# A change to a kernel

A Trainium2 kernel in raw Bass. Each change is traced through the code before it is run; then its result is given, and at the end why.

## The inputs

From the reference program:

~~~python
kernel_name = 'mk_xattn_seq_d4_seqx_r8_2d69d7'
~~~

The reference program's inputs, by name, type and shape:

~~~text
x: float32 [4, 512, 128]
ctx_1024: float32 [4, 154, 128]
itok_BxS2_4_31999: int32 [4, 154]
ctxb_2048x64: float32 [4, 154, 64]
L0_xattn_A: float32 [64, 64]
L0_xattn_Bmat: float32 [128, 64]
L0_xattn_Cmat: float32 [64, 128]
L0_xattn_W_in: float32 [128, 128]
L0_xattn_b_in: float32 [128]
L0_xattn_W_qkv: float32 [384, 128]
L0_xattn_b_qkv: float32 [384]
L0_xattn_W_o: float32 [128, 128]
L0_xattn_b_o: float32 [128]
L0_xattn_W_prog: float32 [128, 64]
L0_xattn_b_prog: float32 [128]
L0_xattn_g1: float32 [128]
L0_xattn_beta1: float32 [128]
L0_xattn_g2: float32 [128]
L0_xattn_beta2: float32 [128]
L1_xattn_W_qkv: float32 [384, 128]
L1_xattn_b_qkv: float32 [384]
L1_xattn_W_o: float32 [128, 128]
L1_xattn_b_o: float32 [128]
L1_xattn_ln_gamma: float32 [128]
L1_xattn_ln_beta: float32 [128]
L2_xattn_ln1_g: float32 [128]
L2_xattn_ln1_b: float32 [128]
L2_xattn_w_qkv: float32 [384, 128]
L2_xattn_w_prj1: float32 [128, 128]
L2_xattn_b_prj1: float32 [128]
L2_xattn_ln2_g: float32 [128]
L2_xattn_ln2_b: float32 [128]
L2_xattn_w_q: float32 [128, 128]
L2_xattn_w_kv: float32 [256, 128]
L2_xattn_w_prj2: float32 [128, 128]
L2_xattn_b_prj2: float32 [128]
L2_xattn_ln3_g: float32 [128]
L2_xattn_ln3_b: float32 [128]
L2_xattn_w_fc1: float32 [512, 128]
L2_xattn_b_fc1: float32 [512]
L2_xattn_w_fc2: float32 [128, 512]
L2_xattn_b_fc2: float32 [128]
L3_xattn_ln_g: float32 [128]
L3_xattn_ln_b: float32 [128]
L3_xattn_wq: float32 [128, 1024]
L3_xattn_bq: float32 [1024]
L3_xattn_wkv: float32 [128, 2048]
L3_xattn_bkv: float32 [2048]
L3_xattn_wo: float32 [1024, 128]
L3_xattn_bo: float32 [128]
~~~

## The kernel

This version passes the check below. Parts that the changes do not touch are left out, as marked.

~~~python
from contextlib import ExitStack
import numpy as np
import concourse.bass as bass
from concourse import mybir
F32 = mybir.dt.float32
BF16 = mybir.dt.bfloat16
ACT = mybir.ActivationFunctionType
ALU = mybir.AluOpType
AXX = mybir.AxisListType.X
B, T, D = 4, 512, 128
KV, KP = 154, 160
KL = KV - 128
C = 128
NCH = T // C
TOK = B * C
S = 64
HID = 512
EPS = 1e-5
HS3 = 64
# ... lines 20 to 22 left out
KPART = (0, 1, 2, 0, 1, 0)
NCOMBO = len(QPART)
class Layer:
    def __init__(self, name, heads, hd, own_keys=False, causal=False):
        self.name, self.heads, self.hd = name, heads, hd
        self.own_keys, self.causal = own_keys, causal
        self.packs = heads // 4
        self.wide = hd == HS3
        self.per_tile = 1 if hd == 16 else 2
    def leftover(self, c):
        return not self.own_keys and not (self.causal and c == 0)
    def units(self, c):
        out = [("left", 0, 0)] if self.leftover(c) else []
        blocks = range(c + 1) if self.own_keys else range(1)
        return out + [("full", p, k) for p in range(self.packs) for k in blocks]
# ... lines 38 to 41 left out
    def keys(self, c):
        if self.own_keys:
            return (c + 1) * C
        return KV if self.leftover(c) else C
# ... lines 46 to 53 left out
L0 = Layer("L0", 8, 16)
L1 = Layer("L1", 16, 8)
L2S = Layer("L2S", 16, 8, own_keys=True, causal=True)
L2X = Layer("L2X", 16, 8)
L3 = Layer("L3", 16, HS3, causal=True)
ORDER = [L0, L1, L2S, L2X, L3]
# ... lines 60 to 76 left out
    at, out = 0, {}
# ... lines 78 to 83 left out
        self.kind, self.args = kind, args
        self.g0, self.g1, self.mx, self.u, self.f, self.l, self.o = g0, g1, mx, u, f, l, o
        self.nm, self.sp, self.ld, self.ln, self.xd, self.fi, self.op = nm, sp, ld, ln, xd, fi, op
def make_plan():
    count = dict.fromkeys("g0 g1 mx u f l o nm sp ld ln xd fi op".split(), 0)
# ... lines 89 to 163 stand in the diff
        last_block = k == (c if layer.own_keys else 0)
# ... lines 165 to 243 stand in the diff
    ctx = ExitStack()
    def sb(name, shape, dt=F32):
        return ctx.enter_context(nc.sbuf_tensor(name, shape, dt))
    def sem(name):
        return ctx.enter_context(nc.semaphore(name))
    with ctx:
# ... lines 250 to 254 left out
        def P(name):
            for (at, _), t in zip(places, par):
                if name in at:
                    o, n = at[name]
                    return t[:, o:o + n]
            raise KeyError(name)
# ... lines 261 to 263 left out
        X = sb("residual", [128, NCH, B, D])
        Z = sb("normed", [128, B, D])
        XT = sb("normedT", [128, TOK])
        QF = sb("projected", [128, B * KP])
        SPL = sb("parts", [128, 3, B * KP], BF16)
        QS = sb("query_stack", [128, 2, 8, TOK], BF16)
# ... lines 270 to 279 stand in the diff
        early_at, n_early = columns(EARLY)
        EA = ARENA[:, 3 * T * B:3 * T * B + n_early]
        def early(name):
            o, n = early_at[name]
            return EA[:, o:o + n].rearrange("p (b n) -> p b n", b=B)
        VW = sb("values", [128, B * 16 * 16 + B * 4 * 128])
# ... lines 286 to 289 left out
        VAR = sb("values_arena", [128, B * 16 * 65])
        V0 = VAR[:, 0:B * 8 * 32].rearrange("p (b h n) -> p b h n", b=B, h=8)
        V0L = VAR[:, B * 8 * 32:2 * B * 8 * 32].rearrange("p (b k n) -> p b k n", b=B, k=2)
        VS = VAR[:, 0:B * NCH * 256].rearrange("p (b c h n) -> p b c h n", b=B, c=NCH, h=16)
        V3 = VAR[:, 0:B * 16 * 65].rearrange("p (b h n) -> p b h n", b=B, h=16)
        ZC = sb("normed_ctx", [128, B, KP])
        CT0, CT3 = VAR[:, 2 * B * 256:2 * B * 256 + B * KP].rearrange("p (b n) -> p b n", b=B), ZC
# ... lines 297 to 301 left out
        NMX = sb("negmax", [128, 2, 16])
        NMR = sb("negmax_rest", [128, 16])
        NM3 = sb("negmax_parts", [128, 2, 128], BF16)
        NMT = sb("negmaxT", [128, 2, 128], BF16)
        REC = sb("reciprocals", [128, 16])
        ST = sb("stats", [128, B, 6])
        MV = sb("mean_var", [128, B, 2])
        RS = sb("rstd", [128, 3, B])
        PM = sb("probs_sum", [128, B])
        SB = sb("scaled_bias", [128, 16])
        parts_dram = nc.dram_tensor("parts_dram", [3, 128, B * KP], BF16).ap()
        banks = [ctx.enter_context(nc.psum_tensor(f"bank{i}", [128, 512], F32)) for i in range(8)]
        MB, SBK, OB, G0, G1 = banks[0:2], banks[2:4], banks[4:6], banks[6], banks[7]
        early_in, consts_in, x_in = sem("early_loaded"), sem("consts_loaded"), sem("x_loaded")
        par_in = [sem(f"params_loaded{i}") for i in range(3)]
        stored, stacked, out_done = sem("parts_stored"), sem("stack_loaded"), sem("output_stored")
        g0_full, g0_free = sem("g0_full"), sem("g0_free")
        g1_full, g1_free = sem("g1_full"), sem("g1_free")
        mx_full, mx_free = sem("max_scores_full"), sem("max_scores_free")
        nm_ready = sem("negmax_ready")
        s_full, p_ready, pv_done, o_free = sem("scores_full"), sem("probs_ready"), sem("probs_used"), sem("attended_free")
        dve_step, pool_step = sem("dve_step"), sem("pool_step")
        var_ready, rstd_ready, z_ready = sem("var_ready"), sem("rstd_ready"), sem("z_ready")
        split_ready, operand_ready, fills, x_done = sem("split_ready"), sem("operand_ready"), sem("fills"), sem("x_done")
        bias_ready = sem("scaled_bias_ready")
        au_ready, silu_ready, y_ready, states_ready = sem("au_ready"), sem("silu_ready"), sem("y_ready"), sem("states_ready")
        def wait(eng, s, n):
            if n > 0:
                eng.wait_ge(s, n)
# ... lines 331 to 348 left out
        def _(sp):
# ... lines 350 to 352 left out
            sp.dma_start(con[:, :], consts_dram[:, :]).then_inc(consts_in, 16)
            for c in range(NCH):
# ... lines 355 to 368 stand in the diff
                        wait(sp, pv_done, last_use(layer))
                    for k in range(NCOMBO):
                        part = parts_dram[(QPART if what == "q" else KPART)[k], :, 0:n]
# ... lines 372 to 394 left out
        def _(pool):
            steps = [0]
            def link(ins):
                steps[0] += 1
                ins.then_inc(pool_step, 1)
                pool.wait_ge(pool_step, steps[0])
            def put(out, value):
                link(nc.gpsimd.memset(out, value))
            def last_put(out, value, n):
                nc.gpsimd.memset(out, value).then_inc(fills, 1)
                pool.wait_ge(fills, n)
            def ones_left(t, at, width, stride):
# ... lines 407 to 413 stand in the diff
                        put(QS[:, :, :, :].rearrange("p a g n -> p (a g n)").bitcast(F32), 0.0)
                        put(KAW[:, :], 0.0)
# ... lines 416 to 419 left out
                    elif name == "layer 1":
# ... lines 421 to 424 left out
                        for ones in ones_left(VAL, 8, 8, 32):
                            put(ones, 1.0)
# ... lines 427 to 448 stand in the diff
                        pool.wait_ge(fills, 1)
                    pool.wait_ge(var_ready, st.ln + 1)
                    nc.gpsimd.tensor_tensor(RS[0:p, 1, :], RS[0:p, 0, :], RS[0:p, 2, :], ALU.pow).then_inc(rstd_ready, 1)
        @block.tensor
        def _(pe):
            def mm(out, lhsT, rhs, start=True, stop=True):
                return nc.tensor.matmul(out, lhsT, rhs, start=start, stop=stop, skip_group_check=True)
# ... lines 456 to 461 left out
            for st in plan:
# ... lines 463 to 486 left out
                elif k == "own_values":
                    pe.wait_ge(g0_free, st.g0)
                    for b in range(B):
# ... lines 490 to 500 stand in the diff
                    parameters(f"{layer.name}wk")
                    src = operand(layer).rearrange("p b n -> p (b n)")
                    for half in range(2):
                        wait(pe, g1_free, st.g1 + half)
                        mm(G1[:, 0:2 * KP], P(f"{layer.name}wk"), src[:, half * 2 * KP:(half + 1) * 2 * KP]).then_inc(g1_full, 1)
# ... lines 506 to 519 stand in the diff
                        ins = mm(G0[:, b * D:(b + 1) * D], src[:, b, 0:128], w)
                    ins.then_inc(g0_full, 1)
                    pe.wait_ge(g0_free, st.g0 + 1)
                    n = layer.packs * layer.hd
                    for j in range(4):
                        wj = w.rearrange("p (k j d) -> p k j d", j=4, d=layer.hd)[:, :, j, :]
                        for b in range(B):
# ... lines 527 to 553 stand in the diff
                        o = (h - h0) * n
# ... lines 555 to 564 left out
                elif k == "negmaxT":
                    layer, b = st.args
                    pe.wait_ge(nm_ready, st.nm)
# ... lines 568 to 577 stand in the diff
                        for p in range(layer.packs):
# ... lines 579 to 586 left out
                    else:
                        for j in range(4):
# ... lines 589 to 592 left out
                            if layer.masked_block(c) == kb:
                                mm(out, K("identb"), K("maskT"), start=False, stop=False)
# ... lines 595 to 607 stand in the diff
                    if layer.own_keys:
# ... lines 609 to 682 left out
                elif k == "mlp2":
                    c = st.args[0]
                    pe.wait_ge(g1_free, st.g1)
# ... lines 686 to 697 stand in the diff
                                                  CTX3[:, (4 * half + t) * 128:(4 * half + t + 1) * 128], P("ident"))
                    ins.then_inc(g0_full, 1)
# ... lines 700 to 706 left out
        def _(act):
            def affine_copy(out, in_, bias=None, scale=1.0):
                if bias is None:
                    return nc.scalar.activation(out, in_, ACT.Copy, scale=scale)
                return nc.scalar.activation(out, in_, ACT.Identity, bias=bias, scale=scale)
            act.wait_ge(par_in[0], 16)
            act.wait_ge(par_in[1], 16)
            for st in plan:
                k = st.kind
                if k == "project":
# ... lines 717 to 724 left out
                    elif layer is L1:
                        act.wait_ge(bias_ready, 1)
                        bias = SB[:, 1:2]
# ... lines 728 to 739 stand in the diff
                    wait(act, g0_full, st.g0)
                    for half in range(2):
                        act.wait_ge(g1_full, st.g1 + half + 1)
# ... lines 743 to 763 stand in the diff
                        w = layer.packs * C
# ... lines 765 to 785 left out
                elif k == "scan":
                    for t in range(1, T):
                        c, col = divmod(t - 1, C)
                        act.wait_ge(y_ready, t)
                        nc.scalar.activation(ZT[0:S, t, :], MB[c % 2][0:S, col * B:(col + 1) * B], ACT.Silu)\
# ... lines 791 to 801 stand in the diff
            steps = [0]
            def link(ins):
                steps[0] += 1
                ins.then_inc(dve_step, 1)
                dve.wait_ge(dve_step, steps[0])
            def over_batches(row):
                return row.unsqueeze(1).broadcast_to([128, B, D])
# ... lines 809 to 821 left out
            for st in plan:
                k = st.kind
                if k == "ln":
                    what, c = st.args
                    p = 32 if what == "ctxl" else 128
                    src = X[:, c, :, :] if what == "x" else early(what)
# ... lines 828 to 833 stand in the diff
                    for b in range(B):
# ... lines 835 to 840 stand in the diff
                        ins = nc.vector.tensor_scalar(Z[0:p, b, :], src[0:p, b, :], MV[0:p, b, 0:1], RS[0:p, 1, b:b + 1],
# ... lines 842 to 858 left out
                elif k == "turn":
# ... lines 860 to 864 left out
                    else:
                        g, be = {L0: ("L0g1", "L0be1"), "u": ("L0g2", "L0be2"), L2S: ("L2g1", "L2b1"),
# ... lines 867 to 888 stand in the diff
                        .then_inc(g0_free, 1)
                    dve.wait_ge(g0_full, st.g0 + 2)
                    for j in range(4):
                        r = slice(32 * j, 32 * j + KL)
                        ins = nc.vector.tensor_copy(vl[r, :, :, 32 * j:32 * j + hd],
# ... lines 894 to 916 stand in the diff
                    nc.vector.tensor_reduce(NMX[:, b % 2, h0:h0 + n_h],
# ... lines 918 to 924 stand in the diff
                    split3([NM3[:, b % 2, 16 * s:16 * s + n] for s in range(3)], NMX[:, b % 2, 0:n], NMR[:, 0:n])\
                        .then_inc(nm_ready, 1)
                elif k == "attended1":
# ... lines 928 to 932 left out
                    nc.vector.tensor_tensor(CTK[:, b % 2, :].rearrange("p (h n) -> p h n", n=hd), w[:, :, 0:hd],
                                            REC[:, 0:n].unsqueeze(2).broadcast_to([128, n, hd]), ALU.mult).then_inc(g0_free, 1)
                elif k in ("back", "state_out", "mlp2"):
                    c = st.args[-1]
                    bias = {"state_out": "L0bprog", "mlp2": "bfc2"}.get(k) or f"{st.args[0].name}bo"
                    dve.wait_ge(g0_full, st.g0 + 1)
                    link(nc.vector.tensor_tensor(X[:, c, :, :], G0[:, :].rearrange("p (b n) -> p b n", b=B), X[:, c, :, :], ALU.add))
                    ins = nc.vector.tensor_tensor(X[:, c, :, :], X[:, c, :, :], over_batches(P(bias)), ALU.add)
                    ins.then_inc(g0_free, 1)
                    dve.wait_ge(g0_free, st.g0 + 1)
                    if not (k == "back" and st.args[0] is L1):
                        nc.vector.tensor_copy(REC[:, 0:1], MV[:, 0, 0:1]).then_inc(x_done, 1)
                elif k == "affine":
                    c = st.args[0]
                    dve.wait_ge(z_ready, st.ln)
                    link(nc.vector.tensor_tensor(X[:, c, :, :], Z[:, :, :], over_batches(P("L1g")), ALU.mult))
                    nc.vector.tensor_tensor(X[:, c, :, :], X[:, c, :, :], over_batches(P("L1b")), ALU.add).then_inc(x_done, 1)
# ... lines 950 to 960 left out
                                                ALU.add).then_inc(states_ready, 1)
# ... lines 962 to 968 stand in the diff
                    rec = REC[:, 4 * p:4 * p + 4]
                    link(nc.vector.reciprocal(rec, w[:, :, HS3]))
# ... lines 971 to 977 stand in the diff
                                            ALU.add).then_inc(g0_free, 1)
# ... lines 979 to 997 left out
    ctx = a["ctx_1024"]
# ... lines 999 to 1038 left out
        for n, cols in names:
# ... lines 1040 to 1047 left out
        for part in range(3):
            maxsel[16 * part + h, h] = 1
            leftsel[16 * part + h, h // 4, h % 4] = 1
    later = (r[None, :] > q[:, None])
    left = (r[:, None] % 32 > q[None, :])
# ... lines 1053 to 1064 left out
~~~

## The check

Each version is built for the chip and then run in the instruction-level simulator with its race detector on. The run must end, and the outputs must be finite and agree with the reference within bounds. A version can fail by a data race, a semaphore race, a deadlock, NaN or inf, wrong values, a read of memory that it has not written, or a refusal by the build. The simulator fills memory that was never written with NaN and refuses most reads of bytes that still belong to an earlier tile.

## Change 1, to the kernel above

~~~diff
--- before.py
+++ after.py
@@ -89,75 +89,89 @@
     plan = []
     ended = {}
     closed = [0]
+    needs = {}
+    fill_no = {}
+    todo, urgent = [], []
     def add(kind, *args, **events):
         plan.append(Step(kind, args, **count))
         for k, n in events.items():
             count[k] += n
-    def split(layer, what, i):
-        add("split", layer, what, i, sp=1, ld=layer.per_tile * NCOMBO)
-    def front(layer, i, c):
-        def norm():
-            if layer is not L1:
-                add("ln", "x", c, ln=1)
-        def project():
-            add("turn", layer, c, g0=1)
-            if layer is L3:
-                add("project3", c, g1=8)
-                return
-            add("project", layer, "q", g1=1)
-            split(layer, "q", i)
-            if layer.own_keys:
-                add("project", layer, "k", g1=1)
-                split(layer, "k", i)
-                add("own_values", c, g0=1)
-        return norm, project
-    def key_prep(layer):
-        if layer in (L0, L3):
-            add("operand", layer, op=1)
-        if layer is L3:
-            add("keys3", g1=16)
-        else:
+    def later(kind, *args, **events):
+        return lambda: add(kind, *args, **events)
+    def split(layer, what, i, fill):
+        add("split", layer, what, i, fill_no[fill], sp=1, ld=layer.per_tile * NCOMBO)
+    def norm(what, c):
+        return [later("ln", what, c), later("norm", what, c, ln=1)]
+    def project(layer, what, i, fill):
+        add("project", layer, what, g1=1)
+        split(layer, what, i, fill)
+        needs["stack", i] = count["ld"]
+    def own_values(i, c):
+        add("own_values", c, fill_no["own keys"], g0=1)
+        needs["values", i] = count["g0"]
+    def front(i):
+        layer, c = instances[i]
+        out = [] if layer is L1 else norm("x", c)
+        out.append(later("turn", layer, c, g0=1))
+        if layer is not L3:
+            out.append(lambda: project(layer, "q", i, "start"))
+        if layer.own_keys:
+            out += [lambda: project(layer, "k", i, "own keys"), lambda: own_values(i, c)]
+        return out
+    def project3(c, b):
+        def half(h):
+            add("project3", c, b, h, g1=1)
+            needs["queries", c, b] = count["g1"]
+        return [lambda: half(0), lambda: half(1)]
+    def key_prep(layer, fill):
+        def keys():
             add("keys", layer, g1=2)
-            split(layer, "k", 0)
-    def value_prep(layer):
-        add("values3" if layer is L3 else "values", layer, g0=12 if layer is L3 else 2)
-    def attention(layer, i, c, hooks):
+            split(layer, "k", 0, fill)
+            needs["keys", layer.name] = count["ld"]
+        return [keys]
+    def value_prep(layer, fill):
+        def values():
+            add("values", layer, fill_no[fill], g0=2)
+            needs["values", layer.name] = count["g0"]
+        return [values]
+    def keys3(t):
+        add("keys3", t, fill_no["layer 3"], g1=2)
+        needs["keys", L3.name] = count["g1"]
+    def values3(b, part):
+        add("values3", b, part, fill_no["layer 3"], g0=1)
+        needs["values", L3.name] = count["g0"]
+    def fill(name, pieces=1):
+        def piece(k):
+            add("fill", name, k, pieces, fi=int(k == pieces - 1))
+            fill_no[name] = count["fi"]
+        return [lambda k=k: piece(k) for k in range(pieces)]
+    def mlp(c):
+        return norm("x", c) + [later("turn", "mlp", c, g0=1), later("mlp1", c, g1=4), later("mlp2", c, g0=1, xd=1)]
+    def back(layer, c):
+        out = [later("back", layer, c, g0=1, xd=int(layer is not L1))]
+        if layer is L0:
+            out += norm("x", c) + [later("turn", "u", c, g0=1), later("u1", g1=1), later("u2", c, g0=1)]
+        if layer is L1:
+            out += norm("x", c) + [later("affine", c, xd=1)]
+        if layer is L2X:
+            out += mlp(c)
+        return out
+    def maxima(batch, at, n):
+        i, layer, c, b = batch
         n_banks = len(layer.max_banks(c))
-        units = layer.units(c)
-        def maxima(b, at, n):
-            lo, hi = n_banks * at // n, n_banks * (at + 1) // n
-            for m in range(lo, hi):
-                add("max", layer, i, c, b, m, mx=1)
-        maxima(0, 0, 1)
-        add("negmax", layer, i, 0, nm=1)
-        add("negmaxT", layer, 0, g1=1)
-        held = None
-        for b in range(B):
-            for k, unit in enumerate(units):
-                full = unit[0] == "full"
-                add("score", layer, i, c, b, unit, u=1, f=int(full), l=int(not full))
-                scored = plan[-1]
-                if held is not None:
-                    attend(layer, c, *held)
-                if b + 1 < B:
-                    maxima(b + 1, k, len(units))
-                if not layer.wide:
-                    if b and k == 1:
-                        add("attended1", layer, b - 1, closed[0], g0=1)
-                    if b and k == 2:
-                        add("attended2", layer, b - 1, g1=1)
-                held = (b, unit, scored)
-            if b + 1 < B:
-                add("negmax", layer, i, b + 1, nm=1)
-                add("negmaxT", layer, b + 1, g1=1)
-            for hook in hooks.get(b, []):
-                hook()
-        attend(layer, c, *held)
-        ended[i] = count["f"]
-        if not layer.wide:
-            add("attended1", layer, B - 1, closed[0], g0=1)
-            add("attended2", layer, B - 1, g1=1)
-    def attend(layer, c, b, unit, scored):
+        for m in range(n_banks * at // n, n_banks * (at + 1) // n):
+            if layer.wide:
+                loads, g1 = 0, max(needs["queries", c, b], needs["keys", L3.name])
+            else:
+                loads, g1 = max(needs["stack", i], 0 if layer.own_keys else needs["keys", layer.name]), 0
+            add("max", layer, i, c, b, m, loads, g1, mx=1)
+    def negmax(batch):
+        add("negmax", batch[1], batch[3], nm=1)
+    def negmaxT(batch):
+        add("negmaxT", batch[1], batch[3], g1=1)
+        needs["negmax"] = count["g1"]
+    def attend(batch, unit, scored):
+        i, layer, c, b = batch
         if unit[0] == "left":
             return
         _, p, k = unit
@@ -165,79 +179,119 @@
         last_pack = p == layer.packs - 1
         closes = last_block and (layer.wide or last_pack)
         opens = k == 0 and (layer.wide or p == 0)
-        add("attend", layer, c, b, p, k, scored, opens, last_block, o=int(closes))
+        values = needs["values", i if layer.own_keys else layer.name]
+        add("attend", layer, c, b, p, k, scored, opens, last_block, values, o=int(closes))
         if closes:
             closed[0] = scored.f + 1
         if layer.wide:
             add("weigh3", c, b, p, closed[0])
+            if p % 2:
+                urgent.append(later("turn3", b, p // 2, count["o"], g0=1))
             if last_pack:
-                for half in range(2):
-                    add("turn3", b, half, g0=1)
-                add("out3", c, b, g0=1, xd=1)
-    def fill(name):
-        add("fill", name, fi=1)
-    fill("start")
-    add("ln", "ctx", 0, ln=1)
-    add("ctx_turn", 0, g0=1)
-    add("ln", "ctxl", 0, ln=1)
-    add("ctx_turn", 1, g0=1)
-    key_prep(L0)
-    value_prep(L0)
-    def state_input(c):
-        add("ln", "x", c, ln=1)
-        add("turn", "u", c, g0=1)
-        add("u1", g1=1)
-        add("u2", c, g0=1)
+                urgent.append(later("out3", c, b, g0=1, xd=1))
+    def run(first, end, tasks):
+        batches = [(i, *instances[i], b) for i in range(first, end) for b in range(B)]
+        maxima(batches[0], 0, 1)
+        negmax(batches[0])
+        negmaxT(batches[0])
+        held = before = None
+        for n, batch in enumerate(batches):
+            i, layer, c, b = batch
+            following = batches[n + 1] if n + 1 < len(batches) else None
+            todo.extend(tasks(i, b))
+            units = layer.units(c)
+            n_units = len(units)
+            spread = max(1, n_units - 2)
+            turned = needs["negmax"]
+            for k, unit in enumerate(units):
+                turn_now = following and k == n_units - 1
+                if turn_now and n_units > 3:
+                    negmaxT(following)
+                add("score", layer, i, c, b, unit, turned, u=1, f=int(unit[0] == "full"), l=int(unit[0] == "left"))
+                scored = plan[-1]
+                if turn_now and n_units <= 3:
+                    negmaxT(following)
+                if held is not None:
+                    attend(*held)
+                held = (batch, unit, scored)
+                if following and k < spread:
+                    maxima(following, k, spread)
+                    if k == spread - 1:
+                        negmax(following)
+                if before and not before[1].wide:
+                    if k == 1:
+                        add("attended1", before[1], before[3], closed[0], g0=1)
+                    if k == 2:
+                        add("attended2", before[1], before[3], g1=1)
+                        if before[3] == B - 1:
+                            todo.extend(back(before[1], before[2]))
+                if urgent:
+                    urgent.pop(0)()
+                slots = (B - b) * n_units - k
+                for _ in range(min(len(todo), max(1, -(-len(todo) // slots))) if b or k else 0):
+                    todo.pop(0)()
+            if b == B - 1:
+                ended[i] = count["f"]
+            before = batch
+        attend(*held)
+        i, layer, c, b = before
+        if layer.wide:
+            while urgent:
+                urgent.pop(0)()
+        else:
+            add("attended1", layer, b, closed[0], g0=1)
+            add("attended2", layer, b, g1=1)
+            todo.extend(back(layer, c))
+    def flush():
+        while todo:
+            todo.pop(0)()
     instances = [(layer, c) for layer in ORDER for c in range(NCH)]
-    fronts = [front(layer, i, c) for i, (layer, c) in enumerate(instances)]
-    fronts[0][0]()
-    fronts[0][1]()
-    for i, (layer, c) in enumerate(instances):
-        hooks = {}
-        ahead = i + 1 < len(instances) and not (layer is L0 and c == NCH - 1) \
-            and not (layer is L2X and c == NCH - 1) and layer is not L3
-        if ahead:
-            hooks[0] = [fronts[i + 1][0]]
-            hooks[1] = [fronts[i + 1][1]]
+    at = {layer.name: NCH * n for n, layer in enumerate(ORDER)}
+    todo += fill("start")
+    for n, what in enumerate(("ctx", "ctxl")):
+        todo += norm(what, 0) + [later("ctx_turn", n, g0=1)]
+    todo.append(later("operand", L0, op=1))
+    todo += key_prep(L0, "start") + front(0) + value_prep(L0, "start")
+    flush()
+    def tasks0(i, b):
+        return front(i + 1) if b == 0 and i + 1 < NCH else []
+    run(0, NCH, tasks0)
+    todo += fill("layer 1") + key_prep(L1, "layer 1") + value_prep(L1, "layer 1")
+    flush()
+    add("scan")
+    for k in range(NCH):
+        add("state_out", k, g0=1, xd=1)
+    todo += front(at["L1"])
+    flush()
+    def tasks1(i, b):
+        layer, c = instances[i]
+        if b > 0:
+            return []
+        out = front(i + 1)
         if layer is L1 and c == 0:
-            hooks[3] = [lambda: fill("own keys")]
-            hooks[2] = [lambda: add("late_params")]
+            out += [later("late_params")] + fill("own keys", 6)
         if layer is L2S and c == 1:
-            hooks[2] = [lambda: key_prep(L2X)]
-            hooks[3] = [lambda: value_prep(L2X)]
+            out += key_prep(L2X, "layer 1") + value_prep(L2X, "layer 1")
         if layer is L2X and c == 0:
-            hooks[2] = [lambda: fill("layer 3")]
-            hooks[3] = [lambda: key_prep(L3)]
-        attention(layer, i, c, hooks)
-        if layer is not L3:
-            add("back", layer, c, g0=1, xd=int(layer is not L1))
-        if layer is L1:
-            add("ln", "x", c, ln=1)
-            add("affine", c, xd=1)
-        if layer is L0:
-            state_input(c)
-        if layer is L0 and c == NCH - 1:
-            fill("layer 1")
-            key_prep(L1)
-            value_prep(L1)
-            add("scan")
-            for k in range(NCH):
-                add("state_out", k, g0=1, xd=1)
-            fronts[i + 1][0]()
-            fronts[i + 1][1]()
-        if layer is L2X and c == NCH - 1:
-            fill("layer 3 left")
-            value_prep(L3)
-            for k in range(NCH):
-                add("ln", "x", k, ln=1)
-                add("turn", "mlp", k, g0=1)
-                add("mlp1", k, g1=4)
-                add("mlp2", k, g0=1, xd=1)
-            fronts[i + 1][0]()
-            fronts[i + 1][1]()
-        if layer is L3 and c < NCH - 1:
-            fronts[i + 1][0]()
-            fronts[i + 1][1]()
+            out += fill("layer 3", 6) + [later("operand", L3, op=1)]
+        if layer is L2X and c > 0:
+            steps3 = [lambda t=t: keys3(t) for t in range(8)] + \
+                [lambda b=b, part=part: values3(b, part) for b in range(B) for part in range(3)]
+            out += steps3[(c - 1)::NCH - 1]
+        return out
+    run(at["L1"], at["L3"], tasks1)
+    for b in range(B):
+        urgent += project3(0, b)
+    while urgent:
+        urgent.pop(0)()
+    def tasks3(i, b):
+        c = instances[i][1]
+        out = project3(c, B - 1) if b == 0 and c else []
+        if c + 1 < NCH:
+            out += front(i + 1) if b == 0 else project3(c + 1, b - 1)
+        return out
+    run(at["L3"], len(instances), tasks3)
+    flush()
     return plan, dict(count), ended
 def build(nc, x_dram, early_dram, params_dram, consts_dram, out_dram):
     plan, total, ended = make_plan()
@@ -270,10 +324,11 @@
         Q3 = QS[:, :, :, :].rearrange("p a g n -> p (a g n)").bitcast(F32).rearrange("p (g n) -> p g n", g=8)
         KAW = sb("key_stack", [128, 16 * B * KP // 2])
         KA = KAW[:, :].bitcast(BF16).rearrange("p (h n) -> p h n", h=16)
-        V3L = KAW[:, 0:B * 4 * 260].rearrange("p (b k n) -> p b k n", b=B, k=4)
-        ARENA = sb("own_key_stack", [128, 16 * B * T // 2])
-        KS = ARENA[:, :].bitcast(BF16).rearrange("p (c h n) -> p c h n", c=NCH, h=16)
+        ARENA = sb("own_key_stack", [128, 16 * B * T // 2 + 64])
+        KS = ARENA[:, 0:16 * B * T // 2].bitcast(BF16).rearrange("p (c h n) -> p c h n", c=NCH, h=16)
         K3 = ARENA[:, 0:16 * B * KP].rearrange("p (h n) -> p h n", h=16)
+        V3L = ARENA[:, 16 * B * KP:16 * (B * KP + 260)].rearrange("p (b k n) -> p b k n", b=B, k=4)
+        HT = ARENA[:, 16 * (B * KP + 260):16 * (B * KP + 260) + 4 * TOK].rearrange("p (j n) -> p j n", j=4)
         UT = ARENA[:, 0:T * B].rearrange("p (t b) -> p t b", b=B)
         ZT = ARENA[:, T * B:2 * T * B].rearrange("p (t b) -> p t b", b=B)
         SS = ARENA[:, 2 * T * B:3 * T * B].rearrange("p (b t) -> p b t", b=B)
@@ -355,14 +410,14 @@
                 sp.dma_start(X[:, c, :, :], x_dram[:, c * C:(c + 1) * C, :].rearrange("b t f -> t b f")).then_inc(x_in, 16)
             for st in plan:
                 if st.kind == "split":
-                    layer, what, i = st.args
+                    layer, what, i, filled = st.args
                     n = TOK if what == "q" or layer.own_keys else B * KP
                     rows = layer.hd
                     sp.wait_ge(split_ready, st.sp + 1)
                     wait(sp, stacked, 16 * st.ld)
                     sp.dma_start(parts_dram[:, :, 0:n].rearrange("s p n -> p s n"), SPL[:, :, 0:n]).then_inc(stored, 16)
                     sp.wait_ge(stored, 16 * (st.sp + 1))
-                    wait(sp, fills, st.fi)
+                    sp.wait_ge(fills, filled)
                     if what == "q":
                         wait(sp, pv_done, ended.get(i - 2, 0))
                     elif not layer.own_keys:
@@ -407,7 +462,8 @@
                 return [t[32 * j:32 * j + KL, :, :, j * stride + at:j * stride + at + width] for j in range(4)]
             for st in plan:
                 if st.kind == "fill":
-                    name, n = st.args[0], st.fi + 1
+                    name, piece, pieces = st.args
+                    n = st.fi + 1
                     if name == "start":
                         put(RS[:, 2, :], -0.5)
                         put(NM3[:, :, :], 0.0)
@@ -427,22 +483,27 @@
                         pool.wait_ge(g0_free, st.g0)
                         last_put(ZT[0:S, 0, :], 0.0, n)
                     elif name == "own keys":
-                        pool.wait_ge(g0_full, st.g0)
-                        pool.wait_ge(x_done, st.xd)
-                        pool.wait_ge(pv_done, st.f - 1)
-                        put(VS[:, :, :, :, 8:16].rearrange("p b c h n -> p (b c h) n"), 1.0)
-                        last_put(ARENA[:, :], 0.0, n)
+                        if piece == 0:
+                            pool.wait_ge(g0_full, st.g0)
+                            pool.wait_ge(x_done, st.xd)
+                            put(VS[:, :, :, :, 8:16].rearrange("p b c h n -> p (b c h) n"), 1.0)
+                        w = ARENA.shape[1] // pieces
+                        part = ARENA[:, piece * w:ARENA.shape[1] if piece == pieces - 1 else (piece + 1) * w]
+                        if piece < pieces - 1:
+                            put(part, 0.0)
+                        else:
+                            last_put(part, 0.0, n)
                     elif name == "layer 3":
-                        pool.wait_ge(pv_done, st.f - 3)
-                        put(V3[:, :, :, 64:65], 1.0)
-                        last_put(ARENA[:, 0:16 * B * KP], 0.0, n)
-                    elif name == "layer 3 left":
-                        pool.wait_ge(pv_done, st.f)
-                        put(V3L[:, :, :, :], 0.0)
-                        ones = ones_left(V3L, HS3, 1, 65)
-                        for o in ones[:-1]:
-                            put(o, 1.0)
-                        last_put(ones[-1], 1.0, n)
+                        if piece == 0:
+                            pool.wait_ge(pv_done, ended[3 * NCH - 1])
+                            put(V3[:, :, :, 64:65], 1.0)
+                        w = 16 * (B * KP + 260) // pieces
+                        put(ARENA[:, piece * w:16 * (B * KP + 260) if piece == pieces - 1 else (piece + 1) * w], 0.0)
+                        if piece == pieces - 1:
+                            ones = ones_left(V3L, HS3, 1, 65)
+                            for o in ones[:-1]:
+                                put(o, 1.0)
+                            last_put(ones[-1], 1.0, n)
                 elif st.kind == "ln":
                     p = 32 if st.args[0] == "ctxl" else 128
                     if st.ln == 0:
@@ -490,11 +551,14 @@
                         ins = mm(G0[:, b * D:(b + 1) * D], XT[:, b * C:(b + 1) * C], P("L2Swv"))
                     ins.then_inc(g0_full, 1)
                 elif k == "project3":
-                    pe.wait_ge(g0_free, st.g0)
+                    c, b, half = st.args
+                    pe.wait_ge(g0_free, st.g0)
+                    pe.wait_ge(g1_free, st.g1)
                     parameters("L3wq")
-                    for t in range(8):
-                        pe.wait_ge(g1_free, st.g1 + t)
-                        mm(G1[:, :], P("L3wq")[:, t * 128:(t + 1) * 128], XT[:, :]).then_inc(g1_full, 1)
+                    for t in range(4):
+                        w = (4 * half + t) * 128
+                        ins = mm(G1[:, t * C:(t + 1) * C], P("L3wq")[:, w:w + 128], XT[:, b * C:(b + 1) * C])
+                    ins.then_inc(g1_full, 1)
                 elif k == "keys":
                     layer = st.args[0]
                     wait(pe, operand_ready, st.op)
@@ -506,14 +570,13 @@
                 elif k == "keys3":
                     pe.wait_ge(operand_ready, st.op)
                     parameters("L3wk")
-                    src = CT3[:, :, :].rearrange("p b n -> p (b n)")
-                    for t in range(8):
-                        for half in range(2):
-                            pe.wait_ge(g1_free, st.g1 + 2 * t + half)
-                            mm(G1[:, 0:2 * KP], P("L3wk")[:, t * 128:(t + 1) * 128],
-                               src[:, half * 2 * KP:(half + 1) * 2 * KP]).then_inc(g1_full, 1)
+                    src, t = CT3[:, :, :].rearrange("p b n -> p (b n)"), st.args[0]
+                    for half in range(2):
+                        pe.wait_ge(g1_free, st.g1 + half)
+                        mm(G1[:, 0:2 * KP], P("L3wk")[:, t * 128:(t + 1) * 128],
+                           src[:, half * 2 * KP:(half + 1) * 2 * KP]).then_inc(g1_full, 1)
                 elif k == "values":
-                    layer = st.args[0]
+                    layer, _ = st.args
                     src, w = operand(layer), P(f"{layer.name}wv")
                     wait(pe, g0_free, st.g0)
                     for b in range(B):
@@ -527,27 +590,23 @@
                             ins = mm(G0[32 * j:32 * j + 32, b * n:(b + 1) * n], src[:, b, 128:KP], wj)
                     ins.then_inc(g0_full, 1)
                 elif k == "values3":
-                    g = st.g0
+                    b, part, _ = st.args
                     w = P("L3wv")
-                    for b in range(B):
-                        for half in range(2):
-                            pe.wait_ge(g0_free, g)
-                            mm(G0[:, :], CT3[:, b, 0:128], w[:, half * 512:(half + 1) * 512]).then_inc(g0_full, 1)
-                            g += 1
-                        pe.wait_ge(g0_free, g)
+                    pe.wait_ge(g0_free, st.g0)
+                    if part < 2:
+                        ins = mm(G0[:, :], CT3[:, b, 0:128], w[:, part * 512:(part + 1) * 512])
+                    else:
                         for j in range(4):
                             wj = w.rearrange("p (k j d) -> p k j d", j=4, d=HS3)[:, :, j, :]
                             ins = mm(G0[32 * j:32 * j + 32, 0:256], CT3[:, b, 128:KP], wj)
-                        ins.then_inc(g0_full, 1)
-                        g += 1
+                    ins.then_inc(g0_full, 1)
                 elif k == "max":
-                    layer, i, c, b, m = st.args
+                    layer, i, c, b, m, loads, g1 = st.args
                     h0, n_h = layer.max_banks(c)[m]
                     n = layer.keys(c)
-                    if b == 0 and m == 0:
-                        wait(pe, stacked, 16 * st.ld)
-                        wait(pe, g1_free, st.g1)
-                        wait(pe, fills, st.fi)
+                    if m == 0:
+                        wait(pe, stacked, 16 * loads)
+                        wait(pe, g1_free, g1)
                     wait(pe, mx_free, st.mx - 1)
                     bank = MB[st.mx % 2]
                     for h in range(h0, h0 + n_h):
@@ -568,10 +627,10 @@
                     pe.wait_ge(g1_free, st.g1)
                     mm(G1[:, 0:C], NM3[:, b % 2, :], K("identb")).then_inc(g1_full, 1)
                 elif k == "score":
-                    layer, i, c, b, unit = st.args
+                    layer, i, c, b, unit, turned = st.args
                     kind, p, kb = unit
                     if unit == layer.units(c)[0]:
-                        pe.wait_ge(g1_free, st.g1)
+                        pe.wait_ge(g1_free, turned)
                     wait(pe, p_ready, st.u - 1)
                     bank = SBK[st.u % 2]
                     if kind == "left":
@@ -595,13 +654,12 @@
                             ins = mm(out, K("maxsel")[:, h * 128:(h + 1) * 128], NMT[:, b % 2, :], start=False)
                     ins.then_inc(s_full, 1)
                 elif k == "attend":
-                    layer, c, b, p, kb, scored, opens, last = st.args
+                    layer, c, b, p, kb, scored, opens, last, values = st.args
                     pe.wait_ge(p_ready, scored.u + 1)
                     if opens:
                         wait(pe, o_free, st.o - 1)
                         if b == 0:
-                            pe.wait_ge(g0_free, st.g0)
-                            wait(pe, fills, st.fi)
+                            pe.wait_ge(g0_free, values)
                     bank = OB[st.o % 2]
                     left = layer.leftover(c)
                     pr, pl = PR[:, scored.f % 3, :], PL[:, (scored.l - 1) % 2, p * C:(p + 1) * C]
@@ -686,12 +744,12 @@
                     pe.wait_ge(g0_free, st.g0)
                     for b in range(B):
                         for j in range(4):
-                            ins = mm(G0[:, b * D:(b + 1) * D], Q3[:, 4 * (c % 2) + j, b * C:(b + 1) * C],
+                            ins = mm(G0[:, b * D:(b + 1) * D], HT[:, j, b * C:(b + 1) * C],
                                      P("fc2")[:, j * 128:(j + 1) * 128], start=j == 0, stop=j == 3)
                     ins.then_inc(g0_full, 1)
                 elif k == "turn3":
-                    b, half = st.args
-                    pe.wait_ge(o_free, st.o)
+                    b, half, packs = st.args
+                    pe.wait_ge(o_free, packs)
                     pe.wait_ge(g0_free, st.g0)
                     for t in range(4):
                         ins = nc.tensor.transpose(G0[:, t * C:(t + 1) * C],
@@ -728,12 +786,14 @@
                     affine_copy(QF[:, 0:TOK], G1[:, :], bias, float(layer.hd) ** -0.5 if what == "q" else 1.0)\
                         .then_inc(g1_free, 1)
                 elif k == "project3":
-                    act.wait_ge(pv_done, st.f)
-                    act.wait_ge(g0_full, st.g0)
+                    c, b, half = st.args
                     act.wait_ge(bias_ready, 2)
-                    for t in range(8):
-                        act.wait_ge(g1_full, st.g1 + t + 1)
-                        affine_copy(Q3[:, t, :], G1[:, :], SB[:, 2 + t:3 + t], HS3 ** -0.5).then_inc(g1_free, 1)
+                    act.wait_ge(g1_full, st.g1 + 1)
+                    for t in range(4):
+                        u = 4 * half + t
+                        ins = affine_copy(Q3[:, u, b * C:(b + 1) * C], G1[:, t * C:(t + 1) * C],
+                                          SB[:, 2 + u:3 + u], HS3 ** -0.5)
+                    ins.then_inc(g1_free, 1)
                 elif k == "keys":
                     layer = st.args[0]
                     wait(act, split_ready, st.sp)
@@ -743,21 +803,21 @@
                         affine_copy(QF[:, half * 2 * KP:(half + 1) * 2 * KP], G1[:, 0:2 * KP],
                                     None if layer is L2X else P(f"{layer.name}bk")).then_inc(g1_free, 1)
                 elif k == "keys3":
-                    act.wait_ge(fills, st.fi)
+                    t, filled = st.args
+                    act.wait_ge(fills, filled)
                     act.wait_ge(par_in[2], 16)
-                    for t in range(8):
-                        for half in range(2):
-                            act.wait_ge(g1_full, st.g1 + 2 * t + half + 1)
-                            cols = slice(half * 2 * KP, (half + 1) * 2 * KP)
-                            affine_copy(K3[0:64, 2 * t, cols], G1[0:64, 0:2 * KP], P("L3bk")[0:64, t:t + 1])
-                            affine_copy(K3[64:128, 2 * t + 1, cols], G1[64:128, 0:2 * KP], P("L3bk")[64:128, t:t + 1])\
-                                .then_inc(g1_free, 1)
+                    for half in range(2):
+                        act.wait_ge(g1_full, st.g1 + half + 1)
+                        cols = slice(half * 2 * KP, (half + 1) * 2 * KP)
+                        affine_copy(K3[0:64, 2 * t, cols], G1[0:64, 0:2 * KP], P("L3bk")[0:64, t:t + 1])
+                        affine_copy(K3[64:128, 2 * t + 1, cols], G1[64:128, 0:2 * KP], P("L3bk")[64:128, t:t + 1])\
+                            .then_inc(g1_free, 1)
                 elif k == "negmaxT":
                     layer, b = st.args
                     act.wait_ge(g1_full, st.g1 + 1)
                     affine_copy(NMT[:, b % 2, :], G1[:, 0:C]).then_inc(g1_free, 1)
                 elif k == "score":
-                    layer, i, c, b, unit = st.args
+                    layer, i, c, b, unit, _ = st.args
                     act.wait_ge(s_full, st.u + 1)
                     if unit[0] == "left":
                         wait(act, pv_done, st.f - layer.packs)
@@ -791,11 +851,10 @@
                             .then_inc(silu_ready, 1)
                 elif k == "mlp1":
                     c = st.args[0]
-                    act.wait_ge(pv_done, st.f)
                     act.wait_ge(g0_full, st.g0)
                     for j in range(4):
                         act.wait_ge(g1_full, st.g1 + j + 1)
-                        nc.scalar.activation(Q3[:, 4 * (c % 2) + j, :], G1[:, :], ACT.Gelu, bias=P("bfc1")[:, j:j + 1])\
+                        nc.scalar.activation(HT[:, j, :], G1[:, :], ACT.Gelu, bias=P("bfc1")[:, j:j + 1])\
                             .then_inc(g1_free, 1)
         @block.vector
         def _(dve):
@@ -828,6 +887,7 @@
                     if what == "x":
                         dve.wait_ge(x_in, 16 * NCH)
                         wait(dve, x_done, st.xd)
+                    wait(dve, z_ready, st.ln)
                     for b in range(B):
                         ins = nc.vector.bn_stats(ST[0:p, b, :], src[0:p, b, :])
                     link(ins)
@@ -835,6 +895,10 @@
                         ins = nc.vector.bn_aggr(MV[0:p, b, :], ST[0:p, b, :])
                     link(ins)
                     nc.vector.tensor_scalar(RS[0:p, 0, :], MV[0:p, :, 1], EPS, None, ALU.add).then_inc(var_ready, 1)
+                elif k == "norm":
+                    what, c = st.args
+                    p = 32 if what == "ctxl" else 128
+                    src = X[:, c, :, :] if what == "x" else early(what)
                     dve.wait_ge(rstd_ready, st.ln + 1)
                     wait(dve, g0_full, st.g0)
                     for b in range(B):
@@ -867,22 +931,22 @@
                                  L2X: ("L2g2", "L2b2"), "mlp": ("L2g3", "L2b3"), L3: ("L3g", "L3b")}[what]
                         nc.vector.tensor_scalar(XT[:, :], G0[:, :], P(g), P(be), ALU.mult, ALU.add).then_inc(g0_free, 1)
                 elif k == "split":
-                    layer, what, i = st.args
+                    layer, what, i, _ = st.args
                     n = TOK if what == "q" or layer.own_keys else B * KP
                     dve.wait_ge(g1_free, st.g1)
                     wait(dve, stored, 16 * st.sp)
                     split3([SPL[:, s, 0:n] for s in range(3)], QF[:, 0:n], QF[:, 0:n]).then_inc(split_ready, 1)
                 elif k == "own_values":
-                    c = st.args[0]
+                    c, filled = st.args
                     dve.wait_ge(g0_full, st.g0 + 1)
-                    dve.wait_ge(fills, st.fi)
+                    dve.wait_ge(fills, filled)
                     nc.vector.tensor_copy(VS[:, :, c, :, 0:8], G0[:, :].rearrange("p (b h n) -> p b h n", b=B, h=16))\
                         .then_inc(g0_free, 1)
                 elif k == "values":
-                    layer = st.args[0]
+                    layer, filled = st.args
                     v, vl = v_ops(layer)
                     hd, n = layer.hd, layer.packs * layer.hd
-                    dve.wait_ge(fills, st.fi)
+                    dve.wait_ge(fills, filled)
                     wait(dve, pv_done, last_use(layer))
                     dve.wait_ge(g0_full, st.g0 + 1)
                     nc.vector.tensor_copy(v[:, :, :, 0:hd], G0[:, :].rearrange("p (b h n) -> p b h n", b=B, n=hd))\
@@ -894,23 +958,20 @@
                                                     G0[r, 0:B * n].rearrange("p (b k n) -> p b k n", b=B, n=hd))
                     ins.then_inc(g0_free, 1)
                 elif k == "values3":
-                    g = st.g0
-                    dve.wait_ge(fills, st.fi)
-                    for b in range(B):
-                        for half in range(2):
-                            dve.wait_ge(g0_full, g + 1)
-                            nc.vector.tensor_copy(V3[:, b, 8 * half:8 * half + 8, 0:HS3],
-                                                  G0[:, :].rearrange("p (h n) -> p h n", h=8)).then_inc(g0_free, 1)
-                            g += 1
-                        dve.wait_ge(g0_full, g + 1)
+                    b, part, filled = st.args
+                    dve.wait_ge(fills, filled)
+                    dve.wait_ge(g0_full, st.g0 + 1)
+                    if part < 2:
+                        ins = nc.vector.tensor_copy(V3[:, b, 8 * part:8 * part + 8, 0:HS3],
+                                                    G0[:, :].rearrange("p (h n) -> p h n", h=8))
+                    else:
                         for j in range(4):
                             r = slice(32 * j, 32 * j + KL)
                             ins = nc.vector.tensor_copy(V3L[r, b, :, 65 * j:65 * j + HS3],
                                                         G0[r, 0:256].rearrange("p (k n) -> p k n", k=4))
-                        ins.then_inc(g0_free, 1)
-                        g += 1
+                    ins.then_inc(g0_free, 1)
                 elif k == "max":
-                    layer, i, c, b, m = st.args
+                    layer, i, c, b, m, _, _ = st.args
                     h0, n_h = layer.max_banks(c)[m]
                     n = layer.keys(c)
                     dve.wait_ge(mx_full, st.mx + 1)
@@ -918,7 +979,7 @@
                                             MB[st.mx % 2][:, 0:n_h * n].rearrange("p (h n) -> p h n", h=n_h),
                                             AXX, ALU.max, negate=True).then_inc(mx_free, 1)
                 elif k == "negmax":
-                    layer, i, b = st.args
+                    layer, b = st.args
                     dve.wait_ge(mx_free, st.mx)
                     wait(dve, fills, 1)
                     n = layer.heads
@@ -962,7 +1023,7 @@
                 elif k == "weigh3":
                     c, b, p, closed = st.args
                     dve.wait_ge(pv_done, closed)
-                    if p == 0:
+                    if p % 2 == 0:
                         dve.wait_ge(g0_full, st.g0)
                     w = OB[(st.o - 1) % 2][:, 0:260].rearrange("p (h n) -> p h n", h=4)
                     wait(dve, o_free, st.o - 2)
@@ -971,7 +1032,7 @@
                     nc.vector.tensor_tensor(CTX3[:, p * 256:(p + 1) * 256].rearrange("p (h n) -> p h n", h=4), w[:, :, 0:HS3],
                                             rec.unsqueeze(2).broadcast_to([128, 4, HS3]), ALU.mult).then_inc(o_free, 1)
                 elif k == "turn3":
-                    b, half = st.args
+                    b, half, _ = st.args
                     dve.wait_ge(g0_full, st.g0 + 1)
                     nc.vector.tensor_tensor(C3T[:, 4 * half:4 * half + 4, :], G0[:, :].rearrange("p (t n) -> p t n", t=4),
                                             P("L3bv")[:, 4 * half:4 * half + 4].unsqueeze(2).broadcast_to([128, 4, C]),
~~~

### Trace

1. Hunks in order.
   - Planner: `hooks` gives way to a FIFO `todo`, an `urgent` list, and recorded counts in `needs` and `fill_no`. `ln` is split into `ln` and `norm`. `project3`, `keys3` and `values3` are cut into pieces.
   - Buffers: V3L moves from KAW to ARENA, HT is added in ARENA, and ARENA grows by 64 columns.
   - SP: the split waits `fills` at `filled`.
   - Pool: "own keys" and "layer 3" are filled in six pieces, "layer 3 left" is merged in, and two pv_done waits change.
   - PE: project3 works per batch and half on G1 from XT. max, score, attend and turn3 wait recorded counts. mlp2 reads HT.
   - ACT: project3 writes a column slice of Q3, mlp1 writes HT, and both lose pv_done waits.
   - DVE: a z_ready wait is added before bn_stats, `norm` is separate, and values3 and weigh3 are reshaped.

2. ARENA bounds. B*KP = 640. K3 ends at 16*640 = 10240, V3L ends at 16*900 = 14400, and HT adds 4*512 = 2048, giving 16448. ARENA is 16*2048/2 + 64 = 16448. The fit is exact, and growth is 256 bytes per partition. Layer 3 pieces have w = 2400 and cover 0 to 14400, so K3 and V3L are filled. HT is fully written by the four Gelu activations before mlp2 reads it.

3. Does "own keys" overwrite live data without its old pv_done wait? It waits `g0_full` at st.g0, which includes the four state_out groups. PE issues those after every L0 attention, and the Trainium skill's TensorE page says matmuls complete in program order. V0, V0L, CT0 and SS readers on PE are therefore finished. Closed.

4. Does "layer 3" overwrite KS or VS in use? `pool.wait_ge(pv_done, ended[3 * NCH - 1])` names instance 11, the last L2S chunk. Its last attend is issued at k=0 of batch (12,0), before any todo item of that batch, so the wait can be met and the last KS and VS reads precede the fill. Closed.

5. Q3 shares bytes with QS. For chunk 0, ACT waits `g1_full` of a project3 matmul that PE issues after all L2X scores, so the QS reads are over. Within L3, project3(c+1, b-1) is queued in batch b, so it is issued after every score of batch b-1, and ACT writes only columns of b-1. No live column is hit.

6. Are queries planned before `needs["queries", c, b]` is looked up? L3 chunk 0 has four units. todo starts with the six items of back(L2X,3), then three of front(17), then pairs of project3(1,0), (1,1), (1,2). Three items pop in b=0, four in b=1, four in b=2. The eleventh is the second half of project3(1,0), just before batch 3 calls maxima for (1,0). That lookup succeeds.

7. HT reuse: mlp1 on ACT waits `g0_full` at st.g0, covering the earlier mlp2's reads of HT on PE. CTX3: turn3 of half 1 is popped at k=0 of the next batch, before that batch's first weigh3, which at p%2 == 0 waits `g0_full` at st.g0. `packs` is captured when the lambda is created, after both weigh3 steps. These close.

8. XT is a single buffer: every `turn` in the else branch writes `XT[:, :]`, and its table lists both "mlp" and L3. For layers with a q projection, `front` queues turn and project next to each other. For L3, `if layer is not L3` leaves out the projection, so front(16) queues only ln, norm and `turn L3`. Can another turn fall between it and project3(0,b)?

9. Instance 15 (L2X, c=3) by hand.
   - Batch (15,0) begins with `todo.extend(tasks(i, b))`. tasks1 gives front(16): ln, norm, turn(L3,0). It then gives `steps3[2::3]`, ten of 32 steps. todo holds thirteen items.
   - L2X has packs = 4 and a leftover, so five units. At k=2, `before` is batch (14,3), and `todo.extend(back(before[1], before[2]))` appends back(L2X,2): back, ln, norm, turn "mlp", mlp1, mlp2.
   - `todo.pop(0)` is FIFO, so turn(L3,0) comes out first and turn("mlp",2) later.
   - At b=3, k=4, slots = (4-3)*5-4 = 1, so everything left is emitted. turn("mlp",2) therefore lies inside instance 15.

10. After run() returns, `urgent += project3(0, b)` is emitted for four batches. PE reads `XT[:, b * C:(b + 1) * C]`. The last plan step that wrote XT is turn("mlp",2). DVE takes the plan in order, and project3's `pe.wait_ge(g0_free, st.g0)` counts that mlp turn as well as later G0 groups. The read is thus fully ordered after the overwrite: XT holds chunk 2 normalised with L2g3 and L2b3, where chunk 0 with L3g and L3b is needed.

11. Could a later step restore XT? back(L2X,3) is only left in todo at the end of the run, and it is emitted after project3(0,·); its turn would again write mlp data. front(17) writes chunk 1. Nothing rewrites turn(L3,0). Later L3 chunks are sound: front(c+1) follows the mlp(3) turn in the FIFO, and project3(c+1,·) follows that turn, with its last batch queued ahead of the next front.

12. Does the overwrite itself race? The mlp turn on DVE waits `g0_full` at st.g0+1, a PE transpose group issued after the earlier reads of XT. project3 waits for `g0_free`. Each access is ordered and all bytes are written and finite, so the simulator has no hazard or NaN to report from this.

13. Forecast: the certain fault is the stale XT in project3(0, b). L3 queries of the first 128 tokens in all four batches come from chunk 2's mlp input, so attention weights and the output for that chunk are finite but wrong. No race, deadlock or bounds fault appeared in the other places traced; the lines left out add a small uncertainty about an earlier failure.

Verdict before the run: it gives wrong values (chance of passing: 4 in 100).

### Result

The version failed with a data race.

~~~text
RaceCondition: Single-core race (core 0)
WRITE(reciprocals) without proper synchronization with prior op WRITE(reciprocals) which is DVE instruction #1360, but this WRITE is only synchronized with DVE instructions through #1359.
Prior Instruction I-18966 : DVE TensorCopy wait:S[g0_free]>=133 out=[dt.float32@reciprocals_set:[[16, 128], [1, 1]]] in=[dt.float32@mean_var_set:[[8, 128], [1, 1]]]  update:S[x_done]++1
Current Instruction I-18972 : DVE Reciprocal wait:S[g0_full]>=134 out=[dt.float32@reciprocals_set:[[16, 128], [1, 16]]] in=[dt.float32@bank6_set+8:[[512, 128], [32, 16]]]  update:S[dve_step]++1
~~~

## Trying a fix

The message names two DVE writes of `reciprocals`: I-18966, the `TensorCopy` into `REC[:, 0:1]` that raises `x_done`, and I-18972, a 16-column `Reciprocal` that waits `g0_full` 134 and is synchronized only through DVE #1359, while the copy is #1360. The sixteen columns mean `attended1`. Only a later `ln` waits for `x_done` on DVE. The new `todo` order can put `attended1` right behind `back` or `mlp2`, so queue order alone separates the writes. A wait for `st.xd + 1` at the copy protects every later REC writer. The same wait at `weigh3` covers `out3`, whose left-out lines likely use such a copy. Behind this lies the stale XT found in steps 8 to 11; `front(at["L3"])` must directly precede `project3(0, b)`.

~~~diff
--- before.py
+++ after.py
@@ -268,5 +268,5 @@
         if b > 0:
             return []
-        out = front(i + 1)
+        out = front(i + 1) if i + 1 < at["L3"] else []
         if layer is L1 and c == 0:
             out += [later("late_params")] + fill("own keys", 6)
@@ -281,4 +281,5 @@
         return out
     run(at["L1"], at["L3"], tasks1)
+    urgent += front(at["L3"])
     for b in range(B):
         urgent += project3(0, b)
@@ -1004,4 +1005,5 @@
                     if not (k == "back" and st.args[0] is L1):
                         nc.vector.tensor_copy(REC[:, 0:1], MV[:, 0, 0:1]).then_inc(x_done, 1)
+                        dve.wait_ge(x_done, st.xd + 1)
                 elif k == "affine":
                     c = st.args[0]
@@ -1023,4 +1025,5 @@
                 elif k == "weigh3":
                     c, b, p, closed = st.args
+                    wait(dve, x_done, st.xd)
                     dve.wait_ge(pv_done, closed)
                     if p % 2 == 0:
~~~

Each copy completes before DVE goes on, and `st.xd + 1` is the count it reaches, so the wait can be met. Layer 3 chunk 0 now normalises and turns X directly before its projections, with no mlp turn between. The buffer that `attended2` fills is not printed: `back` is now delayed past the next chunk's first `attended2`, which would give wrong values if that buffer is single. That risk and the moved schedule keep the chance moderate. Chance of passing: 57 in 100.

The patched version gave wrong values.

~~~text
output 0 (4, 512, 128): relative error 1.852e-01 (under 2e-2 is asked for); farthest at (0, 498, 57): -0.18068259954452515 for -2.4832119941711426
~~~

### A second try, on top of the first

The race is gone. The simulation now ends, and values fault it: 1.852e-01 relative error, farthest at (0, 498, 57), in batch 0 and chunk 3. `attended2` likely fills one buffer, a column block per batch, which `back` reads; its allocation and body are left out. `back` is queued at k=2 of the next instance's batch 0 behind `front`. In instance 8, with four units, `front(9)` has six items; one is popped at each of k=1, 2, 3 and at batch 1's k=0 and 1. At batch 1's k=2 `attended2` for batch 0 is planned first and overwrites what `back(L1, 3)` still needs. Every access is ordered, so no race shows. `back` must be planned right behind the previous chunk's last `attended2`; making it immediate covers every layer and the run's end.

~~~diff
--- before.py
+++ after.py
@@ -149,5 +149,6 @@
         return norm("x", c) + [later("turn", "mlp", c, g0=1), later("mlp1", c, g1=4), later("mlp2", c, g0=1, xd=1)]
     def back(layer, c):
-        out = [later("back", layer, c, g0=1, xd=int(layer is not L1))]
+        add("back", layer, c, g0=1, xd=int(layer is not L1))
+        out = []
         if layer is L0:
             out += norm("x", c) + [later("turn", "u", c, g0=1), later("u1", g1=1), later("u2", c, g0=1)]
~~~

All four batches are now read by `back` before the next chunk's `attended2`, and PE order keeps the refill behind that read. The residual norms and mlp stay in the queue. `back` may now fall between a pending `ln` and `norm`, but it only reads MV and changes a different chunk of X, and XT is untouched. The single buffer rests on left-out lines, though the wrong batch fits it; another stale buffer could remain. Chance of passing: 77 in 100.

The patched version passed the check.

The pass confirms that with all five hunks no race shows and the values agree (not run on a chip). The patch cures the race, and it gives up the delay of `back` but not that of its followers. The single buffer is a guess at left-out lines that the two runs support. The `weigh3` wait, also a guess, and the two XT hunks were not tested alone.

On "Only a later `ln` waits": that holds on DVE; PE's `turn` and SP's `late_params` and `out3` wait for `x_done` too, and so does `pool.wait_ge(x_done, st.xd)`, but for "own keys" in instance 4, long before the copy in the message.

## Why change 1 failed

The race message gives the first rule: a later DVE write of the same bytes needs a semaphore path from the earlier one, or an explicit drain between them. In the reported pair, `back(L2X, 2)` is popped at k=0 of batch (15,2), and at k=1 batch 3's `max` reductions come before `attended1`, linking nothing. `mlp2` of chunk 2 is popped at k=0 of batch (15,3), the last of its run, where no maxima are planned, so there `attended1` does follow directly. Before the change an `ln`, or the next `negmax` with its `mx_free` wait, always covered the copy of a `back` or `mlp2`.

The second rule: a buffer may be refilled only after its last reader, and waits on counts of earlier plan steps cannot mend a plan that refills it first. The old planner added `back` directly after the last `attended2`. For XT it ran `norm` and `project` of layer 3 together, after every mlp turn.

For a chip the race is unclear. The Trainium skill's Vector page measures stale same-engine reads that one intervening DVE op removes, but this is a write after a write. In the reported pair reductions intervene, so harm looks unlikely (not run); behind `mlp2` of chunk 2 none do. The wrong plan orders would give wrong values there too.

The trace in hindsight. No step visited `REC`. Step 7 checked HT and CTX3, and step 9 placed `back(L2X,2)` in instance 15 without asking what its DVE lines leave unordered. Nor did a step ask whether `attended2` of the next chunk could be planned ahead of a queued `back`, although step 6 counted pops in the same way for the queries.

Step 9 also miscounted: `steps3` has 8 + 12 = 20 entries, so `steps3[2::3]` gives six and todo starts with nine items. Step 13's "No race" covered only the places traced.

The verdict of wrong values missed the race that was reported first. The stale XT of steps 8 to 11 survives the recount, but no run showed it alone: the first try already moved `front(at["L3"])`, so the wrong values that followed had another source. The patched version holds both repairs.

To carry over. When steps that ran back to back become separately popped tasks, list every buffer, scratch included, whose only protection was the step that followed or the plan order itself, and check which writer of that buffer can now come between.
